# Layer-1 PSUM bank assignment and its PE/Activation handshake in a raw-semaphore DLRM tower

A Trainium2 kernel in raw Bass, reviewed for correctness before it was run.

## The reference

~~~python
import numpy as np
import jax
import jax.numpy as jnp
def _softmax(x, axis=-1):
    return jax.nn.softmax(x, axis=axis)
def _gelu(x):
    return jax.nn.gelu(x, approximate=True)
def _silu(x):
    return jax.nn.silu(x)
def _sigmoid(x):
    return jax.nn.sigmoid(x)
def _layernorm(x, axis=-1, eps=1e-05):
    m = jnp.mean(x, axis=axis, keepdims=True)
    v = jnp.var(x, axis=axis, keepdims=True)
    return (x - m) / jnp.sqrt(v + eps)
def _scatter_add(tgt, idx, src, axis=0):
    return tgt.at[idx].add(src)
def _segment_sum(src, seg, n):
    return jax.ops.segment_sum(src, seg, n)
kernel_name = 'mk_dlrm_tower_d1_rec_r8_887ed9'
def setup_inputs(seed: int=0):
    np.random.seed(seed)
    _w = jnp.asarray
    def _rec_inputs():
        import jax
        import jax.numpy as jnp
        _tk = jax.random.key(seed)
        ids = jnp.stack([jax.random.randint(jax.random.fold_in(_tk, 200 + f), (2048,), 0, v, jnp.int32) for f, v in enumerate([1250, 125000, 12500, 1000, 12500, 12500, 12500, 1000, 1250, 1000, 1000, 1000, 12500, 1000, 1250, 1000, 12500, 1000, 12500, 12500, 1250, 1000, 1000, 12500, 1000, 1000])], axis=1)
        tbl_0 = 0.05 * jax.random.normal(jax.random.fold_in(_tk, 500 + 0), (1250, 128), jnp.float32)
        tbl_1 = 0.05 * jax.random.normal(jax.random.fold_in(_tk, 500 + 1), (125000, 128), jnp.float32)
        tbl_2 = 0.05 * jax.random.normal(jax.random.fold_in(_tk, 500 + 2), (12500, 128), jnp.float32)
        tbl_3 = 0.05 * jax.random.normal(jax.random.fold_in(_tk, 500 + 3), (1000, 128), jnp.float32)
        tbl_4 = 0.05 * jax.random.normal(jax.random.fold_in(_tk, 500 + 4), (12500, 128), jnp.float32)
        tbl_5 = 0.05 * jax.random.normal(jax.random.fold_in(_tk, 500 + 5), (12500, 128), jnp.float32)
        tbl_6 = 0.05 * jax.random.normal(jax.random.fold_in(_tk, 500 + 6), (12500, 128), jnp.float32)
        tbl_7 = 0.05 * jax.random.normal(jax.random.fold_in(_tk, 500 + 7), (1000, 128), jnp.float32)
        tbl_8 = 0.05 * jax.random.normal(jax.random.fold_in(_tk, 500 + 8), (1250, 128), jnp.float32)
        tbl_9 = 0.05 * jax.random.normal(jax.random.fold_in(_tk, 500 + 9), (1000, 128), jnp.float32)
        tbl_10 = 0.05 * jax.random.normal(jax.random.fold_in(_tk, 500 + 10), (1000, 128), jnp.float32)
        tbl_11 = 0.05 * jax.random.normal(jax.random.fold_in(_tk, 500 + 11), (1000, 128), jnp.float32)
        tbl_12 = 0.05 * jax.random.normal(jax.random.fold_in(_tk, 500 + 12), (12500, 128), jnp.float32)
        tbl_13 = 0.05 * jax.random.normal(jax.random.fold_in(_tk, 500 + 13), (1000, 128), jnp.float32)
        tbl_14 = 0.05 * jax.random.normal(jax.random.fold_in(_tk, 500 + 14), (1250, 128), jnp.float32)
        tbl_15 = 0.05 * jax.random.normal(jax.random.fold_in(_tk, 500 + 15), (1000, 128), jnp.float32)
        tbl_16 = 0.05 * jax.random.normal(jax.random.fold_in(_tk, 500 + 16), (12500, 128), jnp.float32)
        tbl_17 = 0.05 * jax.random.normal(jax.random.fold_in(_tk, 500 + 17), (1000, 128), jnp.float32)
        tbl_18 = 0.05 * jax.random.normal(jax.random.fold_in(_tk, 500 + 18), (12500, 128), jnp.float32)
        tbl_19 = 0.05 * jax.random.normal(jax.random.fold_in(_tk, 500 + 19), (12500, 128), jnp.float32)
        tbl_20 = 0.05 * jax.random.normal(jax.random.fold_in(_tk, 500 + 20), (1250, 128), jnp.float32)
        tbl_21 = 0.05 * jax.random.normal(jax.random.fold_in(_tk, 500 + 21), (1000, 128), jnp.float32)
        tbl_22 = 0.05 * jax.random.normal(jax.random.fold_in(_tk, 500 + 22), (1000, 128), jnp.float32)
        tbl_23 = 0.05 * jax.random.normal(jax.random.fold_in(_tk, 500 + 23), (12500, 128), jnp.float32)
        tbl_24 = 0.05 * jax.random.normal(jax.random.fold_in(_tk, 500 + 24), (1000, 128), jnp.float32)
        tbl_25 = 0.05 * jax.random.normal(jax.random.fold_in(_tk, 500 + 25), (1000, 128), jnp.float32)
        _rk = jax.random.fold_in(_tk, 7)
        r_dense_features = -0.000520686 + 1.00062 * jax.random.normal(jax.random.fold_in(_rk, 101), (2048, 128), jnp.float32)
        W_top1 = 0.0405887 * jax.random.normal(jax.random.fold_in(_tk, 801), (607, 512), jnp.float32)
        W_top2 = 0.0441942 * jax.random.normal(jax.random.fold_in(_tk, 802), (512, 256), jnp.float32)
        W_top3 = 0.0625 * jax.random.normal(jax.random.fold_in(_tk, 803), (256, 1), jnp.float32)
        b_top1 = jnp.zeros((512,), jnp.float32)
        b_top2 = jnp.zeros((256,), jnp.float32)
        return (r_dense_features, ids, tbl_0, tbl_1, tbl_2, tbl_3, tbl_4, tbl_5, tbl_6, tbl_7, tbl_8, tbl_9, tbl_10, tbl_11, tbl_12, tbl_13, tbl_14, tbl_15, tbl_16, tbl_17, tbl_18, tbl_19, tbl_20, tbl_21, tbl_22, tbl_23, tbl_24, tbl_25, W_top1, b_top1, W_top2, b_top2, W_top3)
    r_dense_features, ids, tbl_0, tbl_1, tbl_2, tbl_3, tbl_4, tbl_5, tbl_6, tbl_7, tbl_8, tbl_9, tbl_10, tbl_11, tbl_12, tbl_13, tbl_14, tbl_15, tbl_16, tbl_17, tbl_18, tbl_19, tbl_20, tbl_21, tbl_22, tbl_23, tbl_24, tbl_25, W_top1, b_top1, W_top2, b_top2, W_top3 = _rec_inputs()
    def _L0_rec_setup():
        import jax, jax.numpy as jnp
        import numpy as np
        NUM_SPARSE = 26
        EMBED_DIM = 128
        BATCH = 2048
        key = jax.random.key(seed)
        k1, k2 = jax.random.split(key)
        dense_features = jax.random.normal(k1, (BATCH, EMBED_DIM), dtype=jnp.float32)
        sparse_features = jax.random.normal(k2, (BATCH, NUM_SPARSE, EMBED_DIM), dtype=jnp.float32)
        return {'dense_features': dense_features, 'sparse_features': sparse_features}
    _L0_rec_all = _L0_rec_setup()
    _L0_rec_in = {k: v for k, v in _L0_rec_all.items() if k in ()}
    del _L0_rec_all
    return {'r_dense_features': r_dense_features, 'ids': ids, 'tbl_0': tbl_0, 'tbl_1': tbl_1, 'tbl_2': tbl_2, 'tbl_3': tbl_3, 'tbl_4': tbl_4, 'tbl_5': tbl_5, 'tbl_6': tbl_6, 'tbl_7': tbl_7, 'tbl_8': tbl_8, 'tbl_9': tbl_9, 'tbl_10': tbl_10, 'tbl_11': tbl_11, 'tbl_12': tbl_12, 'tbl_13': tbl_13, 'tbl_14': tbl_14, 'tbl_15': tbl_15, 'tbl_16': tbl_16, 'tbl_17': tbl_17, 'tbl_18': tbl_18, 'tbl_19': tbl_19, 'tbl_20': tbl_20, 'tbl_21': tbl_21, 'tbl_22': tbl_22, 'tbl_23': tbl_23, 'tbl_24': tbl_24, 'tbl_25': tbl_25, 'W_top1': W_top1, 'b_top1': b_top1, 'W_top2': W_top2, 'b_top2': b_top2, 'W_top3': W_top3}
def reference(r_dense_features, ids, tbl_0, tbl_1, tbl_2, tbl_3, tbl_4, tbl_5, tbl_6, tbl_7, tbl_8, tbl_9, tbl_10, tbl_11, tbl_12, tbl_13, tbl_14, tbl_15, tbl_16, tbl_17, tbl_18, tbl_19, tbl_20, tbl_21, tbl_22, tbl_23, tbl_24, tbl_25, W_top1, b_top1, W_top2, b_top2, W_top3):
    import jax
    import jax.numpy as jnp
    def _L0_rec_ref(dense_features, sparse_features):
        import jax, jax.numpy as jnp
        import numpy as np
        NUM_SPARSE = 26
        EMBED_DIM = 128
        BATCH = 2048
        F = NUM_SPARSE + 1
        combined = jnp.concatenate([dense_features[:, None, :], sparse_features], axis=1)
        interactions = jnp.einsum('bfd,bgd->bfg', combined, combined)
        iu, ju = jnp.triu_indices(F, k=1)
        interactions_flat = interactions[:, iu, ju]
        return jnp.concatenate([dense_features, interactions_flat], axis=1)
    e = jnp.stack([tbl_0[ids[:, 0]], tbl_1[ids[:, 1]], tbl_2[ids[:, 2]], tbl_3[ids[:, 3]], tbl_4[ids[:, 4]], tbl_5[ids[:, 5]], tbl_6[ids[:, 6]], tbl_7[ids[:, 7]], tbl_8[ids[:, 8]], tbl_9[ids[:, 9]], tbl_10[ids[:, 10]], tbl_11[ids[:, 11]], tbl_12[ids[:, 12]], tbl_13[ids[:, 13]], tbl_14[ids[:, 14]], tbl_15[ids[:, 15]], tbl_16[ids[:, 16]], tbl_17[ids[:, 17]], tbl_18[ids[:, 18]], tbl_19[ids[:, 19]], tbl_20[ids[:, 20]], tbl_21[ids[:, 21]], tbl_22[ids[:, 22]], tbl_23[ids[:, 23]], tbl_24[ids[:, 24]], tbl_25[ids[:, 25]]], axis=1)
    z = _L0_rec_ref(r_dense_features, e)
    z = z.reshape(z.shape[0], -1)
    h = jnp.concatenate([z, r_dense_features], axis=1)
    h = jnp.maximum(h @ W_top1 + b_top1, 0.0)
    h = jnp.maximum(h @ W_top2 + b_top2, 0.0)
    y = h @ W_top3
    return y
_drawn_inputs = setup_inputs
def setup_inputs(seed=0):
    import zlib
    import numpy as np
    out = dict(_drawn_inputs(seed))
    spreads = {'b_top1': (0.0, 0.1), 'b_top2': (0.0, 0.1)}
    factors = {}
    for name, (base, spread) in spreads.items():
        noise = np.random.default_rng([zlib.crc32(name.encode()), seed]).standard_normal(out[name].shape)
        drawn = base * np.exp(spread * noise) if base else spread * noise
        out[name] = jnp.asarray(drawn.astype(out[name].dtype))
    for name, factor in factors.items():
        out[name] = (out[name] * factor).astype(out[name].dtype)
    return out
~~~

## The kernel before

This version failed with a data race:

~~~text
PsumBankConflict: PSUM bank conflict (core 0): Activation READ(ps_m0) and the earlier PE WRITE(ps_m0) both use PSUM bank 6, partitions 0-31, and nothing orders them: the earlier instruction is PE instruction #520 and engine Activation is only synchronized with PE instructions through #508. Two engines may not access one 2048-byte PSUM bank within the same 32-partition quadrant at the same time, reads included and whether or not their bytes overlap (here partitions 0-127 on PE and 0-127 on Activation): the bank is one single-ported RAM per partition and the hardware does not arbitrate. On trn2 the NEFF runs to completion and NRT reports TRAINIUM_NC_ERROR_TYPE_PSUM_COLLISION (NRT_EXEC_COMPLETED_WITH_ERR, code 1004), a colliding read can return corrupted data and a colliding Activation or DVE write is mostly dropped; measured for every pairing of a PE write, an Activation read or write and a DVE read or write in one block, clean across quadrants and across banks. Order the two with a semaphore wait, or put them on different banks. (neuron-cc's scheduler fences such pairs, in a pass concourse does not run; Tile serializes the accesses to each PSUM bank.)
Prior Instruction I-1963 :  PE Matmult out=[dt.float32@ps_m0_set+256:[[512, 128], [1, 256]]] in=[dt.float32r@x_hi_set+512:[[1024, 117], [1, 256]], dt.float32r@w1_lo_set+1152:[[2048, 117], [1, 128]]] start_tensor_calc=False stop_tensor_calc=True tile_size=(128, 128) tile_position=(0, 0)  update:S[l1_done]++1
[cut]
~~~

~~~python
from contextlib import ExitStack
import concourse.bass as bass
import numpy as np
from concourse import mybir
BATCH, FIELDS, DIM = 2048, 26, 128
FEATURES = FIELDS + 1
SMALL_ROWS = 1000
ONEHOT = [3, 7, 9, 10, 11, 13, 15, 17, 21, 22]
GATHER = [f for f in range(FIELDS) if f not in ONEHOT]
SLOTS = [0] + [1 + f for f in GATHER] + [1 + f for f in ONEHOT]
HALF = 128
BLOCK = 2 * HALF
BLOCKS = BATCH // BLOCK
HALVES = 2 * BLOCKS
SHIFTS = FEATURES // 2
PAIR_F = 9
PAIR_CHUNKS = FEATURES // PAIR_F
PAIR_ROWS = PAIR_F * SHIFTS
N1, N2 = 512, 256
QUAD, QROWS = 4, 32
GROUP_COLS = 64
PCOLS = 2 * FEATURES
TB = 2 * QROWS
def build_tower(nc, dense_t, dense_e, gather_ids, onehot_ids, tables, small_tables, row_numbers,
                identity, w1_pairs, w1_dense, b1, w2, b2, w3, out):
    f32, f32r, i32 = mybir.dt.float32, mybir.dt.float32r, mybir.dt.int32
    ALU, ACT = mybir.AluOpType, mybir.ActivationFunctionType
    NG, NO = len(GATHER), len(ONEHOT)
    GROUP = 4
    GROUPS = [(s, min(GROUP, NG - s)) for s in range(0, NG, GROUP)]
    NGR = len(GROUPS)
    TCHUNKS = 8
    TPART = SMALL_ROWS // TCHUNKS
    UNITS = [range(k, min(k + 2, NO)) for k in range(0, NO, 2)]
    NU = len(UNITS)
    SLOTS_OH = 3
    PART = TCHUNKS // 2
    IDS = 6
    BANK_ROWS = 8
    FILLS = QROWS // BANK_ROWS
    WRAP = FEATURES + SHIFTS
    EW = HALF * FEATURES
    BANDS = [(f, f + PAIR_F) for f in range(0, FEATURES, PAIR_F)]
    WRAPPED = len(BANDS)
    XCHUNKS = PAIR_CHUNKS + 1
    X_ORDER = (PAIR_CHUNKS, *range(PAIR_CHUNKS))
    K1, K2 = N1 // 128, N2 // 128
    LAST = BLOCKS - 1
    scratch = nc.dram_tensor("interaction_scratch", (FEATURES, WRAP, QUAD, TB), f32,
                             kind="Internal").ap()
    ctx = ExitStack()
    with ctx:
        def sb(name, shape, dt=f32):
            return ctx.enter_context(nc.sbuf_tensor(name, shape, dt))
        def sem(name):
            return ctx.enter_context(nc.semaphore(name))
        ident = sb("ident", [128, 128])
        rownum = sb("rownum", [TPART, TCHUNKS])
        idx = sb("idx", [128, HALVES * NG], i32)
        oh_ids = sb("oh_ids", [128, IDS, BLOCK], i32)
        rows = [sb(f"rows{e}", [128, NG, DIM]) for e in range(2)]
        emb = [sb(f"emb{e}", [128, EW]) for e in range(2)]
        tbl = [sb(f"tbl_{p}", [TPART, NO, TCHUNKS, DIM], f32r) for p in ("hi", "lo")]
        onehot = [sb(f"onehot{s}", [TPART, TCHUNKS, BLOCK], f32r) for s in range(SLOTS_OH)]
        dense = sb("dense", [128, BLOCK])
        inter = sb("inter", [128, PCOLS, TB])
        x = sb("x", [128, XCHUNKS, BLOCK])
        xr = [sb(f"x_{p}", [128, XCHUNKS, BLOCK], f32r) for p in ("hi", "lo")]
        w1r = [sb(f"w1_{p}", [128, XCHUNKS, N1], f32r) for p in ("hi", "lo")]
        w2r = [sb(f"w2_{p}", [128, K1, N2], f32r) for p in ("hi", "lo")]
        w3s = sb("w3s", [128, K2])
        b1s = sb("b1s", [128, K1])
        b2s = sb("b2s", [128, K2])
        h = sb("h", [128, 4, BLOCK])
        h1 = h[:, 0:2, :]
        h2 = h[:, 2:4, :]
        h1r = [sb(f"h1_{p}", [128, K1, BLOCK], f32r) for p in ("hi", "lo")]
        yrow = sb("yrow", [1, BLOCK])
        stage = [t[:, :, :].rearrange("p c b -> p (c b)") for t in (x, h)]
        flat = inter[:, :, :].rearrange("p g t -> p (g t)")
        stage += [flat[:, 1024 * s:1024 * (s + 1)] for s in range(2)]
        def pb(name):
            return ctx.enter_context(nc.psum_tensor(name, [128, 512], f32))
        ps_t = [pb(f"ps_t{b}") for b in range(2)]
        ps_o = [pb(f"ps_o{b}") for b in range(2)]
        ps_g = [pb(f"ps_g{b}") for b in range(2)]
        ps_m = [pb(f"ps_m{b}") for b in range(2)]
        last_l1 = [p[:, 0:BLOCK] for p in (*ps_o, *ps_t)]
        last_l2 = [p[:, 0:BLOCK] for p in ps_g]
        rownum_loaded = sem("rownum_loaded")
        ident_loaded = sem("ident_loaded")
        w3_biases_loaded = sem("w3_biases_loaded")
        stage_loaded = [sem(f"stage_loaded{s}") for s in range(len(stage))]
        idx_loaded = [sem(f"idx_loaded{s}") for s in range(2)]
        ids_loaded = [sem(f"ids_loaded{s}") for s in range(IDS)]
        dense_loaded = sem("dense_loaded")
        gathered = [[sem(f"gathered{e}_{g}") for g in range(NGR)] for e in range(2)]
        stage_hi = sem("stage_hi")
        stage_split = sem("stage_split")
        w1_dense_added = sem("w1_dense_added")
        onehot_ready = sem("onehot_ready")
        onehot_used = sem("onehot_used")
        onehot_placed = sem("onehot_placed")
        dense_placed = sem("dense_placed")
        transposed = sem("transposed")
        rows_placed = sem("rows_placed")
        gram_done = sem("gram_done")
        gram_copied = sem("gram_copied")
        inter_stored = [sem(f"inter_stored{b}") for b in range(WRAPPED + 1)]
        last_stored = [sem(f"last_stored{b}") for b in range(WRAPPED + 1)]
        x_loaded = [sem(f"x_loaded{c}") for c in range(XCHUNKS)]
        x_hi = sem("x_hi")
        x_split = sem("x_split")
        l1_done = sem("l1_done")
        h1_ready = sem("h1_ready")
        h1_split = sem("h1_split")
        l2_done = sem("l2_done")
        h2_ready = sem("h2_ready")
        l3_done = sem("l3_done")
        y_copied = sem("y_copied")
        y_stored = sem("y_stored")
        def wait(eng, s, value):
            if value > 0:
                eng.wait_ge(s, value)
        items = [(small_tables[k].rearrange("(p c) d -> p (c d)", c=TCHUNKS), TPART, TCHUNKS * DIM)
                 for k in range(NO)]
        items += [(w1_pairs[:, 0:2, :].rearrange("p c n -> p (c n)"), PAIR_ROWS, 2 * N1),
                  (w1_pairs[:, 2, :], PAIR_ROWS, N1),
                  (w1_dense.rearrange("p c n -> p (c n)"), 128, 2 * N1),
                  (w2.rearrange("p c n -> p (c n)"), 128, K1 * N2)]
        ITEMS = len(items)
        DENSE_ITEM = NO + 2
        def slot_of(n):
            return n % 4 if n < NO else (n - NO) % 2
        def users(n):
            return [m for m in range(n + 1) if slot_of(m) == slot_of(n)]
        def split_of(n):
            if n < NO:
                parts = [t[:, n, :, :].rearrange("p c d -> p (c d)") for t in tbl]
            elif n == NO:
                parts = [t[0:PAIR_ROWS, 0:2, :].rearrange("p c n -> p (c n)") for t in w1r]
            elif n == NO + 1:
                parts = [t[0:PAIR_ROWS, 2, :] for t in w1r]
            elif n == DENSE_ITEM:
                parts = [t[:, PAIR_CHUNKS, :] for t in w1r]
            else:
                parts = [t[:, :, :].rearrange("p c n -> p (c n)") for t in w2r]
            return (N1 if n in (NO + 1, DENSE_ITEM) else 1024, *parts)
        block = ctx.enter_context(nc.Block())
        def store_band(eng, i, b, quads, stored):
            f0, f1 = BANDS[b]
            g1 = min(f1 + SHIFTS, FEATURES)
            eng.wait_ge(gram_copied, 2 * FILLS * (i + 1))
            for q in quads:
                c, s = divmod(q, 2)
                p, col = GROUP_COLS * c + FEATURES * s, FEATURES * s
                eng.dma_start(scratch[f0:f1, f0 + 1:g1, q, :],
                              inter[p + f0:p + f1, col + f0 + 1:col + g1, :]).then_inc(stored[b], 16)
        def store_wrapped(eng, i, quads, stored):
            f0 = SHIFTS + 1
            eng.wait_ge(gram_copied, 2 * FILLS * (i + 1))
            for q in quads:
                c, s = divmod(q, 2)
                p, col = GROUP_COLS * c + FEATURES * s, FEATURES * s
                eng.dma_start(scratch[f0:FEATURES, FEATURES:WRAP, q, :],
                              inter[p + f0:p + FEATURES, col:col + SHIFTS, :]).then_inc(stored[WRAPPED], 16)
        def load_stage(eng, n):
            src, r, w = items[n]
            if len(users(n)) > 1:
                eng.wait_ge(stage_split, users(n)[-2] + 1)
            for p0, p1 in ((0, 112), (112, r)):
                eng.dma_start(stage[slot_of(n)][p0:p1, 0:w], src[p0:p1, :]
                             ).then_inc(stage_loaded[slot_of(n)], 16)
        def load_x(eng, i, c):
            for b in (c, WRAPPED) if c > 0 else (c,):
                if i == LAST and b >= 2:
                    eng.wait_ge(last_stored[b], 16 * QUAD)
                else:
                    eng.wait_ge(inter_stored[b], 16 * QUAD * (i + 1))
            src = bass.AP(tensor=scratch.tensor, offset=(PAIR_F * c * (WRAP + 1) + 1) * BLOCK,
                          ap=[[BLOCK, SHIFTS], [(WRAP + 1) * BLOCK, PAIR_F], [1, BLOCK]])
            eng.dma_start(x[0:PAIR_ROWS, c, :], src).then_inc(x_loaded[c], 16)
        @block.sync
        def _(sp):
            def load_ids(n):
                wait(sp, onehot_ready, 2 * (n - IDS + 1))
                i, k = divmod(n, NO)
                src = onehot_ids[i][:, BLOCK * k:BLOCK * (k + 1)]
                sp.dma_start(oh_ids[:, n % IDS, :], src.to_broadcast([128, BLOCK])
                             ).then_inc(ids_loaded[n % IDS], 16)
            def load_dense(i):
                wait(sp, dense_placed, 2 * i)
                sp.dma_start(dense[:, :], dense_e[i]).then_inc(dense_loaded, 16)
            def load_x_dense(i):
                wait(sp, x_split, XCHUNKS * i)
                if i == 0:
                    sp.wait_ge(stage_split, DENSE_ITEM + 1)
                sp.dma_start(x[:, PAIR_CHUNKS, :], dense_t[i]).then_inc(x_loaded[PAIR_CHUNKS], 16)
            def turn_interactions(i):
                load_x_dense(i)
                for b in range(len(BANDS)):
                    store_band(sp, i, b, range(QUAD), inter_stored)
                store_wrapped(sp, i, range(QUAD), inter_stored)
                load_ids(NO * (i + 1) + NO - 1)
                for c in range(PAIR_CHUNKS):
                    load_x(sp, i, c)
            def store_y(m):
                sp.wait_ge(y_copied, m + 1)
                sp.dma_start(out[m:m + 1, :], yrow[:, :]).then_inc(y_stored, 16)
            def load_idx(s, c0, c1):
                sp.dma_start(idx[:, c0:c1], gather_ids[:, c0:c1]).then_inc(idx_loaded[s], 16)
            load_idx(0, 0, 2 * NG)
            load_ids(0)
            sp.dma_start(rownum[:, :], row_numbers).then_inc(rownum_loaded, 16)
            load_ids(1)
            load_stage(sp, 2)
            load_ids(2)
            sp.dma_start(ident[:, :], identity).then_inc(ident_loaded, 16)
            load_stage(sp, 3)
            load_ids(3)
            load_dense(0)
            load_ids(4)
            load_ids(5)
            load_stage(sp, 4)
            load_ids(6)
            load_idx(1, 2 * NG, HALVES * NG)
            for n in range(5, NO):
                load_stage(sp, n)
                load_ids(n + 2)
            load_dense(1)
            for n in range(NO, ITEMS):
                load_stage(sp, n)
                load_ids(n + 2)
            for dst, src in ((w3s, w3), (b1s, b1), (b2s, b2)):
                sp.dma_start(dst[:, :], src).then_inc(w3_biases_loaded, 16)
            for n in range(ITEMS + 2, 2 * NO - 1):
                load_ids(n)
            for i in range(1, BLOCKS):
                turn_interactions(i - 1)
                if i < LAST:
                    load_dense(i + 1)
                    for n in range(NO * (i + 1), NO * (i + 2) - 1):
                        load_ids(n)
                if i >= 2:
                    store_y(i - 2)
            load_x_dense(LAST)
            for b in range(2):
                store_band(sp, LAST, b, range(0, 2), inter_stored)
            for c in range(PAIR_CHUNKS):
                load_x(sp, LAST, c)
            store_y(LAST - 1)
            store_y(LAST)
            sp.wait_ge(y_stored, 16 * BLOCKS)
        @block.gpsimd
        def _(pool):
            for hh in range(HALVES):
                e = hh % 2
                if e == 0 and hh < 4:
                    pool.wait_ge(idx_loaded[hh // 2], 16)
                for g, (s, n) in enumerate(GROUPS):
                    wait(pool, transposed, NGR * (hh - 2) + g + 1)
                    for k in range(s, s + n):
                        pool.indirect_dma_start(
                            rows[e][:, k, :], None, tables[k],
                            bass.IndirectOffsetOnAxis(ap=idx[:, NG * hh + k:NG * hh + k + 1], axis=0),
                        ).then_inc(gathered[e][g], 16)
            store_wrapped(pool, LAST, range(QUAD), last_stored)
            store_band(pool, LAST, 2, range(QUAD), last_stored)
        @block.tensor
        def _(pe):
            def lookup(i, k):
                n, u = NO * i + k, NU * i + k // 2
                if i == 0:
                    pe.wait_ge(stage_split, k + 1)
                if k % 2 == 0:
                    wait(pe, onehot_placed, 2 * (u - 1))
                o = ps_o[u % 2][:, BLOCK * (k % 2):BLOCK * (k % 2 + 1)]
                for c in range(TCHUNKS):
                    if c % PART == 0:
                        pe.wait_ge(onehot_ready, 2 * n + c // PART + 1)
                    for p in range(2):
                        mm = pe.matmul(o, tbl[p][:, k, c, :], onehot[n % SLOTS_OH][:, c, :],
                                       start=(c + p == 0), stop=(c == TCHUNKS - 1 and p == 1))
                    if c % PART == PART - 1:
                        mm.then_inc(onehot_used, 1)
            def transposes(hh, g):
                e, (s, n) = hh % 2, GROUPS[g]
                q = NGR * hh + g
                pe.wait_ge(gathered[e][g], 16 * n * (hh // 2 + 1))
                wait(pe, rows_placed, q - 1)
                for k in range(n):
                    mm = pe.transpose(ps_t[q % 2][:, 128 * k:128 * (k + 1)], rows[e][:, s + k, :],
                                      ident[:, :])
                mm.then_inc(transposed, 1)
            def grams(hh):
                i, e = divmod(hh, 2)
                pe.wait_ge(rows_placed, NGR * (hh + 1))
                pe.wait_ge(onehot_placed, 2 * NU * (i + 1))
                pe.wait_ge(dense_placed, hh + 1)
                for b in range(FILLS):
                    n = FILLS * hh + b
                    wait(pe, gram_copied, n - 1)
                    for u in range(BANK_ROWS):
                        for c in range(2):
                            a = (2 * QROWS * c + 2 * (BANK_ROWS * b + u)) * FEATURES
                            mm = pe.matmul(ps_g[n % 2][GROUP_COLS * c:GROUP_COLS * c + PCOLS, PCOLS * u:PCOLS * (u + 1)],
                                           emb[e][:, a:a + PCOLS], emb[e][:, a:a + PCOLS],
                                           start=True, stop=True, tile_position=(0, GROUP_COLS * c))
                    mm.then_inc(gram_done, 1)
            def split_products(o, w, v, chunks, n, m=None):
                terms = [(c, a, b) for c in chunks for a, b in ((0, 0), (0, 1), (1, 0))]
                for t, (c, a, b) in enumerate(terms):
                    if m is not None and (a, b) == (0, 0):
                        pe.wait_ge(x_split, XCHUNKS * m + X_ORDER.index(c) + 1)
                    r = PAIR_ROWS if w is w1r and c < PAIR_CHUNKS else 128
                    mm = pe.matmul(o, w[a][0:r, c, 128 * n:128 * (n + 1)], v[b][0:r, c, :],
                                   start=(t == 0), stop=(t == len(terms) - 1))
                return mm
            def layer1(m, n):
                if n == 0:
                    wait(pe, h2_ready, K2 * m)
                    pe.wait_ge(stage_split, DENSE_ITEM + 1)
                if n == 2:
                    wait(pe, y_copied, m)
                o = ps_m[n // 2][:, BLOCK * (n % 2):BLOCK * (n % 2 + 1)]
                split_products(o, w1r, xr, X_ORDER, n, m if n == 0 else None).then_inc(l1_done, 1)
            def layer2(m, n):
                if n == 0:
                    pe.wait_ge(stage_split, ITEMS)
                    pe.wait_ge(h1_split, K1 * (m + 1))
                o = ps_m[0][:, BLOCK * n:BLOCK * (n + 1)]
                split_products(o, w2r, h1r, range(K1), n).then_inc(l2_done, 1)
            def layer3(m):
                if m == LAST:
                    pe.wait_ge(y_copied, m)
                for c in range(K2):
                    pe.wait_ge(h2_ready, K2 * m + c + 1)
                    mm = pe.matmul(ps_m[1][0:1, 0:BLOCK], w3s[:, c:c + 1], h2[:, c, :],
                                   start=(c == 0), stop=(c == K2 - 1))
                mm.then_inc(l3_done, 1)
            def last_layer1(chunks):
                for c in chunks:
                    k = X_ORDER.index(c)
                    if k == 0:
                        pe.wait_ge(rows_placed, NGR * HALVES)
                        pe.wait_ge(onehot_placed, 2 * NU * BLOCKS)
                    r = PAIR_ROWS if c < PAIR_CHUNKS else 128
                    pe.wait_ge(x_hi, XCHUNKS * LAST + k + 1)
                    for n in range(K1):
                        for a in range(2):
                            pe.matmul(last_l1[n], w1r[a][0:r, c, 128 * n:128 * (n + 1)], xr[0][0:r, c, :],
                                      start=(k + a == 0), stop=False)
                    pe.wait_ge(x_split, XCHUNKS * LAST + k + 1)
                    for n in range(K1):
                        mm = pe.matmul(last_l1[n], w1r[0][0:r, c, 128 * n:128 * (n + 1)], xr[1][0:r, c, :],
                                       start=False, stop=(k == XCHUNKS - 1))
                        if k == XCHUNKS - 1:
                            mm.then_inc(l1_done, 1)
            def last_layer2():
                pe.wait_ge(gram_copied, FILLS * HALVES)
                for c in range(K1):
                    pe.wait_ge(h1_ready, 2 * (K1 * LAST + c + 1))
                    for n in range(K2):
                        for a in range(2):
                            pe.matmul(last_l2[n], w2r[a][:, c, 128 * n:128 * (n + 1)], h1r[0][:, c, :],
                                      start=(c + a == 0), stop=False)
                    pe.wait_ge(h1_split, K1 * LAST + c + 1)
                    for n in range(K2):
                        mm = pe.matmul(last_l2[n], w2r[0][:, c, 128 * n:128 * (n + 1)], h1r[1][:, c, :],
                                       start=False, stop=(c == K1 - 1))
                        if c == K1 - 1:
                            mm.then_inc(l2_done, 1)
            def first_body():
                lookup(0, 0)
                lookup(0, 1)
                pe.wait_ge(ident_loaded, 16)
                transposes(0, 0)
                lookup(0, 2)
                lookup(0, 3)
                transposes(0, 1)
                lookup(0, 4)
                lookup(0, 5)
                transposes(0, 2)
                lookup(0, 6)
                transposes(0, 3)
                lookup(0, 7)
                transposes(1, 0)
                lookup(0, 8)
                transposes(1, 1)
                lookup(0, 9)
                transposes(1, 2)
                transposes(1, 3)
                grams(0)
                grams(1)
            def lookups(i):
                for u in range(NU):
                    lookup(i, 2 * u)
                    lookup(i, 2 * u + 1)
                    if u < NGR:
                        transposes(2 * i, u)
            def body(i):
                a, b, m = 2 * i, 2 * i + 1, i - 1
                lookups(i)
                layer1(m, 0)
                layer1(m, 1)
                transposes(b, 0)
                layer1(m, 2)
                layer1(m, 3)
                transposes(b, 1)
                grams(a)
                transposes(b, 2)
                layer2(m, 0)
                transposes(b, 3)
                layer2(m, 1)
                grams(b)
                layer3(m)
            def last_body():
                a, b, m = 2 * LAST, 2 * LAST + 1, LAST - 1
                lookups(LAST)
                layer1(m, 0)
                layer1(m, 1)
                transposes(b, 0)
                layer1(m, 2)
                layer1(m, 3)
                transposes(b, 1)
                grams(a)
                transposes(b, 2)
                transposes(b, 3)
                grams(b)
                layer2(m, 0)
                layer2(m, 1)
            first_body()
            pe.wait_ge(w3_biases_loaded, 16 * 3)
            for i in range(1, LAST):
                body(i)
            last_body()
            last_layer1([PAIR_CHUNKS])
            layer3(LAST - 1)
            last_layer1(range(PAIR_CHUNKS))
            last_layer2()
            layer3(LAST)
        @block.scalar
        def _(act):
            def split_hi(n):
                w, hi, lo = split_of(n)
                s = slot_of(n)
                act.wait_ge(stage_loaded[s], 32 * len(users(n)))
                if n == DENSE_ITEM:
                    act.wait_ge(w1_dense_added, 1)
                nc.scalar.activation(hi, stage[s][0:items[n][1], 0:w], ACT.Copy).then_inc(stage_hi, 1)
            def emb_view(e):
                return emb[e][:, :].rearrange("d (r f) -> d r f", f=FEATURES)
            def place_onehot(i, u):
                n = len(UNITS[u])
                act.wait_ge(onehot_used, 2 * (NO * i + 2 * u + n))
                f = 1 + NG + 2 * u
                for e in range(2):
                    if u == 0:
                        wait(act, gram_done, FILLS * (2 * i - 1 + e))
                    src = ps_o[(NU * i + u) % 2][:, 0:BLOCK * n].rearrange(
                        "d (k e r) -> d e k r", k=n, e=2)[:, e, :, :]
                    dst = emb_view(e)[:, :, f:f + n].rearrange("d r k -> d k r")
                    nc.scalar.activation(dst, src, ACT.Copy).then_inc(onehot_placed, 1)
            def place_dense(i):
                act.wait_ge(dense_loaded, 16 * (i + 1))
                for e in range(2):
                    wait(act, gram_done, FILLS * (2 * i - 1 + e))
                    nc.scalar.activation(emb_view(e)[:, :, 0], dense[:, HALF * e:HALF * (e + 1)], ACT.Copy
                                         ).then_inc(dense_placed, 1)
            def place_rows(hh, g):
                if g == 0:
                    wait(act, gram_done, FILLS * (hh - 1))
                s, n = GROUPS[g]
                q = NGR * hh + g
                act.wait_ge(transposed, q + 1)
                src = ps_t[q % 2][:, 0:128 * n].rearrange("d (k r) -> d r k", r=128)
                nc.scalar.activation(emb_view(hh % 2)[:, :, 1 + s:1 + s + n], src, ACT.Copy
                                     ).then_inc(rows_placed, 1)
            def copy_grams(hh):
                i, e = divmod(hh, 2)
                if e == 0:
                    for stored in inter_stored:
                        wait(act, stored, 16 * QUAD * i)
                    if i == 0:
                        act.wait_ge(stage_split, NO)
                for b in range(FILLS):
                    n = FILLS * hh + b
                    act.wait_ge(gram_done, n + 1)
                    src = ps_g[n % 2][:, 0:BANK_ROWS * PCOLS].rearrange("p (t g) -> p g t", g=PCOLS)
                    t = QROWS * e + BANK_ROWS * b
                    nc.scalar.activation(inter[:, :, t:t + BANK_ROWS], src, ACT.Copy).then_inc(gram_copied, 1)
            def split_x_hi(m, chunks):
                for c in chunks:
                    r = 128 if c == PAIR_CHUNKS else PAIR_ROWS
                    act.wait_ge(x_loaded[c], 16 * (m + 1))
                    if c == PAIR_CHUNKS:
                        wait(act, l1_done, K1 * m)
                    nc.scalar.activation(xr[0][0:r, c, :], x[0:r, c, :], ACT.Copy).then_inc(x_hi, 1)
            def relu1(m, n, src):
                wait(act, h1_split, K1 * m + n - 1)
                if n == 0:
                    wait(act, l2_done, K2 * m)
                if m + n == 0:
                    act.wait_ge(stage_split, ITEMS)
                nc.scalar.activation(h1[:, n % 2, :], src, ACT.Relu, bias=b1s[:, n:n + 1]
                                     ).then_inc(h1_ready, 1)
                nc.scalar.activation(h1r[0][:, n, :], src, ACT.Relu, bias=b1s[:, n:n + 1]
                                     ).then_inc(h1_ready, 1)
            def relus1(m, bank):
                for n in (2 * bank, 2 * bank + 1):
                    act.wait_ge(l1_done, K1 * m + n + 1)
                    relu1(m, n, ps_m[bank][:, BLOCK * (n % 2):BLOCK * (n % 2 + 1)])
            def relus2(m):
                wait(act, l3_done, m)
                act.wait_ge(l2_done, K2 * (m + 1))
                for n in range(K2):
                    nc.scalar.activation(h2[:, n, :], ps_m[0][:, BLOCK * n:BLOCK * (n + 1)],
                                         ACT.Relu, bias=b2s[:, n:n + 1]).then_inc(h2_ready, 1)
            def copy_y(m):
                act.wait_ge(l3_done, m + 1)
                wait(act, y_stored, 16 * m)
                nc.scalar.activation(yrow[:, :], ps_m[1][0:1, 0:BLOCK], ACT.Copy).then_inc(y_copied, 1)
            def first_body():
                load_stage(act, 0)
                load_stage(act, 1)
                for k in range(4):
                    split_hi(k)
                place_onehot(0, 0)
                place_rows(0, 0)
                place_dense(0)
                split_hi(4)
                split_hi(5)
                place_onehot(0, 1)
                place_rows(0, 1)
                split_hi(6)
                split_hi(7)
                place_onehot(0, 2)
                place_rows(0, 2)
                split_hi(8)
                split_hi(9)
                place_rows(0, 3)
                place_onehot(0, 3)
                place_rows(1, 0)
                split_hi(NO)
                place_rows(1, 1)
                split_hi(NO + 1)
                place_onehot(0, 4)
                place_rows(1, 2)
                place_rows(1, 3)
                copy_grams(0)
                split_hi(DENSE_ITEM)
                copy_grams(1)
                split_hi(DENSE_ITEM + 1)
            def place_lookups(i):
                for u in range(NU):
                    place_onehot(i, u)
                    if u < NGR:
                        place_rows(2 * i, u)
                    if u == 0:
                        place_dense(i)
                        if i > 1:
                            copy_y(i - 2)
                    if u == NGR - 1:
                        split_x_hi(i - 1, X_ORDER)
            def body(i):
                a, b, m = 2 * i, 2 * i + 1, i - 1
                place_lookups(i)
                relus1(m, 0)
                place_rows(b, 0)
                relus1(m, 1)
                place_rows(b, 1)
                copy_grams(a)
                place_rows(b, 2)
                place_rows(b, 3)
                relus2(m)
                copy_grams(b)
            def last_body():
                a, b, m = 2 * LAST, 2 * LAST + 1, LAST - 1
                place_lookups(LAST)
                relus1(m, 0)
                place_rows(b, 0)
                relus1(m, 1)
                place_rows(b, 1)
                split_x_hi(LAST, X_ORDER[:1])
                copy_grams(a)
                place_rows(b, 2)
                place_rows(b, 3)
                copy_grams(b)
                for b in range(2):
                    store_band(act, LAST, b, range(2, QUAD), inter_stored)
                relus2(m)
                copy_y(m)
            def last_relus():
                split_x_hi(LAST, X_ORDER[1:])
                for n in range(K1):
                    act.wait_ge(l1_done, K1 * LAST + n + 1)
                    relu1(LAST, n, last_l1[n])
                act.wait_ge(l3_done, LAST)
                for n in range(K2):
                    act.wait_ge(l2_done, K2 * LAST + n + 1)
                    nc.scalar.activation(h2[:, n, :], last_l2[n], ACT.Relu, bias=b2s[:, n:n + 1]
                                         ).then_inc(h2_ready, 1)
            first_body()
            act.wait_ge(w3_biases_loaded, 16 * 3)
            for i in range(1, LAST):
                body(i)
            last_body()
            last_relus()
            copy_y(LAST)
        @block.vector
        def _(dve):
            def split_lo(n):
                r = items[n][1]
                w, hi, lo = split_of(n)
                s = stage[slot_of(n)]
                dve.wait_ge(stage_hi, n + 1)
                nc.vector.tensor_tensor(lo, s[0:r, 0:w], hi.bitcast(f32), ALU.subtract
                                        ).then_inc(stage_split, 1)
            def add_dense_weights():
                s = stage[slot_of(DENSE_ITEM)]
                dve.wait_ge(stage_loaded[slot_of(DENSE_ITEM)], 32 * len(users(DENSE_ITEM)))
                nc.vector.tensor_tensor(s[:, 0:N1], s[:, 0:N1], s[:, N1:2 * N1], ALU.add
                                        ).then_inc(w1_dense_added, 1)
            def make_onehot(n):
                dve.wait_ge(ids_loaded[n % IDS], 16 * (n // IDS + 1))
                for c in range(TCHUNKS):
                    if c % PART == 0:
                        wait(dve, onehot_used, 2 * (n - SLOTS_OH) + c // PART + 1)
                    op = nc.vector.tensor_scalar(onehot[n % SLOTS_OH][:, c, :], oh_ids[0:TPART, n % IDS, :],
                                                 rownum[:, c:c + 1], None, ALU.is_equal)
                    if c % PART == PART - 1:
                        op.then_inc(onehot_ready, 1)
            def split_x_lo(m, places):
                for k in places:
                    c = X_ORDER[k]
                    r = 128 if c == PAIR_CHUNKS else PAIR_ROWS
                    dve.wait_ge(x_hi, XCHUNKS * m + k + 1)
                    nc.vector.tensor_tensor(xr[1][0:r, c, :], x[0:r, c, :],
                                            xr[0][0:r, c, :].bitcast(f32), ALU.subtract
                                            ).then_inc(x_split, 1)
            def split_h1_lo(m, chunks):
                for n in chunks:
                    dve.wait_ge(h1_ready, 2 * (K1 * m + n + 1))
                    nc.vector.tensor_tensor(h1r[1][:, n, :], h1[:, n % 2, :],
                                            h1r[0][:, n, :].bitcast(f32), ALU.subtract
                                            ).then_inc(h1_split, 1)
            for b in range(2):
                nc.vector.memset(ps_g[b][:, :], 0.0)
            dve.wait_ge(rownum_loaded, 16)
            make_onehot(0)
            for k in range(NO):
                if k + 1 < NO:
                    make_onehot(k + 1)
                split_lo(k)
            make_onehot(NO)
            split_lo(NO)
            make_onehot(NO + 1)
            split_lo(NO + 1)
            add_dense_weights()
            make_onehot(NO + 2)
            split_lo(DENSE_ITEM)
            for i in range(1, BLOCKS):
                n = NO * i
                make_onehot(n + 3)
                if i == 1:
                    split_lo(DENSE_ITEM + 1)
                make_onehot(n + 4)
                for k in range(5, NO):
                    make_onehot(n + k)
                split_x_lo(i - 1, range(XCHUNKS))
                if i < LAST:
                    make_onehot(n + NO)
                split_h1_lo(i - 1, (0, 1))
                split_h1_lo(i - 1, (2, 3))
                if i < LAST:
                    make_onehot(n + NO + 1)
                    make_onehot(n + NO + 2)
            split_x_lo(LAST, range(XCHUNKS))
            split_h1_lo(LAST, range(K1))
def kernel(**inputs):
    import concourse.bacc as bacc
    from concourse.bass_utils import run_bass_kernel_spmd
    a = {k: np.asarray(v) for k, v in inputs.items()}
    order = np.arange(BLOCK).reshape(2, 2, 2, QROWS).transpose(2, 0, 3, 1).reshape(-1)
    ids = a["ids"].reshape(BLOCKS, BLOCK, FIELDS)[:, order, :]
    gather_ids = ids[..., GATHER].reshape(BLOCKS, 2, HALF, len(GATHER)).transpose(2, 0, 1, 3).reshape(
        HALF, HALVES * len(GATHER))
    onehot_ids = ids[..., ONEHOT].transpose(0, 2, 1)
    dense_t = a["r_dense_features"].reshape(BLOCKS, BLOCK, DIM).transpose(0, 2, 1)
    w1 = a["W_top1"]
    row_of, n = {}, DIM
    for f in range(FEATURES):
        for g in range(f + 1, FEATURES):
            row_of[f, g] = n
            n += 1
    pairs = [row_of[tuple(sorted((SLOTS[f], SLOTS[(f + k) % FEATURES])))]
             for c in range(PAIR_CHUNKS) for k in range(1, SHIFTS + 1)
             for f in range(PAIR_F * c, PAIR_F * (c + 1))]
    w1_pairs = w1[pairs].reshape(PAIR_CHUNKS, PAIR_ROWS, N1).transpose(1, 0, 2)
    w1_dense = np.stack([w1[:DIM], w1[n:]], axis=1)
    named = {
        "dense_t": dense_t,
        "dense_e": dense_t[:, :, order],
        "gather_ids": gather_ids,
        "onehot_ids": onehot_ids.reshape(BLOCKS, 1, len(ONEHOT) * BLOCK),
        "tables": [a[f"tbl_{f}"] for f in GATHER],
        "small_tables": [a[f"tbl_{f}"] for f in ONEHOT],
        "row_numbers": np.arange(SMALL_ROWS, dtype=np.float32).reshape(SMALL_ROWS // 8, 8),
        "identity": np.eye(128, dtype=np.float32),
        "w1_pairs": w1_pairs,
        "w1_dense": w1_dense,
        "b1": a["b_top1"].reshape(N1 // 128, 128).T,
        "w2": a["W_top2"].reshape(N1 // 128, 128, N2).transpose(1, 0, 2),
        "b2": a["b_top2"].reshape(N2 // 128, 128).T,
        "w3": a["W_top3"].reshape(N2 // 128, 128).T,
    }
    nc = bacc.Bacc("TRN2", target_bir_lowering=False, num_devices=1, dynamic_dma_scratch_size=4096)
    arrays = {}
    def declare(name, array):
        array = np.ascontiguousarray(array)
        arrays[name] = array
        return nc.dram_tensor(name, array.shape, mybir.dt.from_np(array.dtype), kind="ExternalInput").ap()
    args = {}
    for name, v in named.items():
        args[name] = ([declare(f"{name}_{n}", t) for n, t in enumerate(v)] if isinstance(v, list)
                      else declare(name, v))
    args["out"] = nc.dram_tensor("out", (BLOCKS, BLOCK), mybir.dt.float32, kind="ExternalOutput").ap()
    build_tower(nc, **args)
    result = run_bass_kernel_spmd(nc, [arrays], core_ids=[0])
    return result.results[0]["out"].reshape(BATCH, 1)
~~~

## The change

The first top-MLP layer produces four 128-row output groups per block, and Activation should start on each group as soon as it is finished, while the tensor engine computes the next. Groups now alternate between the two `ps_m` banks, so the bank being drained is never the bank being filled. Before a bank is used for its second group, the tensor engine waits on `h1_ready` until Activation has finished reading that bank's first group. The wait that protects the layer-3 output bank moves to group 1, which is now the first to touch `ps_m[1]`.

~~~diff
--- before.py
+++ after.py
@@ -319,11 +319,13 @@
             def layer1(m, n):
                 if n == 0:
                     wait(pe, h2_ready, K2 * m)
                     pe.wait_ge(stage_split, DENSE_ITEM + 1)
-                if n == 2:
+                if n == 1:
                     wait(pe, y_copied, m)
-                o = ps_m[n // 2][:, BLOCK * (n % 2):BLOCK * (n % 2 + 1)]
+                if n >= 2:
+                    pe.wait_ge(h1_ready, 2 * (K1 * m + n - 1))
+                o = ps_m[n % 2][:, BLOCK * (n // 2):BLOCK * (n // 2 + 1)]
                 split_products(o, w1r, xr, X_ORDER, n, m if n == 0 else None).then_inc(l1_done, 1)
             def layer2(m, n):
                 if n == 0:
                     pe.wait_ge(stage_split, ITEMS)
@@ -505,12 +507,12 @@
                 nc.scalar.activation(h1[:, n % 2, :], src, ACT.Relu, bias=b1s[:, n:n + 1]
                                      ).then_inc(h1_ready, 1)
                 nc.scalar.activation(h1r[0][:, n, :], src, ACT.Relu, bias=b1s[:, n:n + 1]
                                      ).then_inc(h1_ready, 1)
-            def relus1(m, bank):
-                for n in (2 * bank, 2 * bank + 1):
+            def relus1(m, pair):
+                for n in pair:
                     act.wait_ge(l1_done, K1 * m + n + 1)
-                    relu1(m, n, ps_m[bank][:, BLOCK * (n % 2):BLOCK * (n % 2 + 1)])
+                    relu1(m, n, ps_m[n % 2][:, BLOCK * (n // 2):BLOCK * (n // 2 + 1)])
             def relus2(m):
                 wait(act, l3_done, m)
                 act.wait_ge(l2_done, K2 * (m + 1))
                 for n in range(K2):
@@ -564,11 +566,11 @@
                         split_x_hi(i - 1, X_ORDER)
             def body(i):
                 a, b, m = 2 * i, 2 * i + 1, i - 1
                 place_lookups(i)
-                relus1(m, 0)
+                relus1(m, (0, 1))
                 place_rows(b, 0)
-                relus1(m, 1)
+                relus1(m, (2, 3))
                 place_rows(b, 1)
                 copy_grams(a)
                 place_rows(b, 2)
                 place_rows(b, 3)
@@ -576,11 +578,11 @@
                 copy_grams(b)
             def last_body():
                 a, b, m = 2 * LAST, 2 * LAST + 1, LAST - 1
                 place_lookups(LAST)
-                relus1(m, 0)
+                relus1(m, (0, 1))
                 place_rows(b, 0)
-                relus1(m, 1)
+                relus1(m, (2, 3))
                 place_rows(b, 1)
                 split_x_hi(LAST, X_ORDER[:1])
                 copy_grams(a)
                 place_rows(b, 2)
~~~

## The check

The check is the build for the chip, then a run in the instruction-level simulator with its race detector on. The run must end, and the outputs must be finite and agree with the reference within bounds. The ways it can end:

A. it passes
B. a data race: two accesses to the same memory (SBUF, PSUM or DRAM) that nothing orders, a PSUM bank conflict among them
C. a semaphore race: a wait that different increments can meet, or an increment or clear that is not ordered with a wait and can change what the wait sees
D. deadlock or hang: instructions wait on each other for ever, whether the build finds the cycle, the simulator stops, or the run times out
E. NaN or inf turns up in an output or on the way
F. wrong values: finite, but they differ from the reference by more than the check allows
G. a read of memory that was never written or still holds another tile's data, or an access out of bounds
H. the build refuses the kernel: no space, an operand or instruction that the hardware rules do not allow, or a check of the builder such as low-precision accumulation
I. the chip stops the program with an error

## The review, before the run

The highest risk is the pair of `ps_m` banks, shared by PE writes (layers 1, 2 and 3) and Activation reads.

**Layer 1 against its relus.** `o = ps_m[n % 2][:, BLOCK * (n // 2):...]` sends groups 0 and 2 to bank 0, and groups 1 and 3 to bank 1. `relus1` reads with the same index expression.
- Group 1 fills bank 1 while relu 0 reads bank 0, so the reported conflict is gone.
- Group 2 waits for `h1_ready >= 2*(4m+1)`. `relu1` increments twice per group, and both of its activations read PSUM, so this count means both reads of group 0 are complete.
- Group 3 waits for `2*(4m+2)`, so both reads of group 1 are complete.
- Relu 2 (bank 0) overlaps only group 3 (bank 1).

**Entering and leaving the banks.**
- Bank 0, group 0: `wait(pe, h2_ready, K2 * m)` covers `relus2(m-1)`.
- Bank 1, group 1: `wait(pe, y_copied, m)` covers `copy_y(m-1)`, which runs in `place_lookups(m+1)` before `relus1`. The move from `n == 2` to `n == 1` is needed and present.
- `layer2(m, 0)` waits for `h1_split >= 4(m+1)`, which follows all eight relu reads of the trip. `relus2` waits for both layer-2 groups before reading bank 0.
- `layer3(m)` waits on `h2_ready`, which comes after every relu read of bank 1.

**Accumulation bits.** The second group's `start=True` clears the bits of the whole bank (the Trainium skill, "PSUM — Partial Sum Buffer"). The first group in that bank is closed and already read. The two layer-2 groups in bank 0 are sequential, and clearing bits leaves data in place.

**Deadlock from the new waits.**
- PE at group 2 needs relu 0. That needs `place_lookups(i)`, `l1_done >= 4m+1`, `l2_done >= 2m` and `h1_split >= 4m-1`.
- The lookups and even-half transposes precede layer 1 on PE, and the last two counts come from the previous trip.
- Relu 1 needs `l1_done >= 4m+2`, and PE issues group 1 with no wait on the current trip's relus.
- At m=0, relu 0 also needs `stage_split >= 14`. DVE reaches `split_lo(DENSE_ITEM + 1)` after `make_onehot(13)`, independent of layer 1.
- Relu 2 needs `h1_split >= 4m+1`. DVE first runs `make_onehot(n + NO)`, whose slot was freed by lookup (i,7) and whose ids SP loads without needing layer 1.

**Code the earlier run never reached.**
- `h1` has two slots; `h1_split >= K1*m+n-1` covers the reader of group n-2.
- `h1r` reuse is guarded by `l2_done >= K2*m`.
- `xr` reuse is guarded by `l1_done >= K1*m` at the first chunk.
- `x` and scratch reuse are guarded by `x_split >= XCHUNKS*i` on SP. Activation and Pool stores in the last block come after `split_x_hi(LAST-1)` observed the loads.
- The last block puts four layer-1 groups in four banks (`ps_o`, `ps_t`) and two layer-2 groups in two (`ps_g`), after `rows_placed`, `onehot_placed` and `gram_copied` totals. Each relu reads a bank PE has left.
- `inter_stored[0]` and `[1]` in the last block get two increments of 16 from SP and two from Activation; the reader waits for the full 512.
- `yrow`: `y_stored >= 16*m` precedes each overwrite. SP stores y for LAST-1 before the final copy needs it.

**Semaphores.** `h1_ready` is incremented only by Activation, in order; `l1_done` only by PE. No wait can be met by a different increment.

**Layout and numerics.** Column halves still hold 256 fp32 each, within a 2 KiB bank. The `order` permutation and scratch position c·128+s·64+e·32+r restore batch order, and `pairs` matches the k-major `load_x` pattern. The arithmetic is unchanged: three-term fp32r splits with fp32 accumulation.

The place deserving the least trust is the last-block tail (`last_layer1`, `last_relus`, Pool stores), because the earlier run stopped long before it. Its counts close on paper.

Chances: A 0.90, B 0.04, C 0.01, D 0.02, E 0.005, F 0.015, G 0.005, H 0.004, I 0.001.

Forecast: A.

## The result

The version passed the check. It also gave the right result on a Trainium2 chip.

## Why

**What the earlier failure pins down.** The earlier report names PE instruction #520 and says Activation was synchronised only through #508. Counting PE compute instructions reproduces both numbers.
- The first body issues 160 lookup matmuls, 32 transposes and 128 gram matmuls, 320 in all.
- `lookups(1)` adds 160 matmuls and 16 transposes, reaching 496.
- `layer1(0, 0)` adds 4 chunks times 3 terms, ending at 508. `layer1(0, 1)` ends at 520.

So Activation had seen group 0 finish and was reading it. PE's write of group 1, through #520, goes into the other half of the same bank, at `ps_m0_set+256`, and nothing ordered Activation's read after it. Disjoint columns do not help, since the report says the bank is one single-ported RAM per partition.

**Groups 0 and 1.** `ps_m[n % 2]` puts group 1 in bank 1 while `relu1` for group 0 reads bank 0. `relus1` uses the same expression, so reads and writes agree. Changing only one side would have read another group's columns.

**Groups 2 and 3.** These return to a used bank, and `pe.wait_ge(h1_ready, 2 * (K1 * m + n - 1))` orders them. `relu1` reads PSUM twice and increments each time.
- Group 2 waits for 8m + 2, the count after both reads of group 0.
- Group 3 waits for 8m + 4, the count after both reads of group 1.

Between group 1 and group 2 PE runs only `transposes(b, 0)`, whose waits say nothing of the relus, so these waits carry the order. Dropping the factor 2 would break it. At m = 0, group 2 would wait for 1 and leave the second read open. From m = 1 on, 4m + 1 would already be met by earlier blocks. This slip was not run.

**Layer-3 output in bank 1.** Group 1 is now the first writer after `copy_y(m - 1)`, and `wait(pe, y_copied, m)` moved with it. A second chain also exists. In `place_lookups`, `copy_y(i - 2)` precedes `split_x_hi(i - 1, X_ORDER)` on Activation. Group 0 waits for `x_split`, which DVE raises only after `x_hi`. The moved wait states the order directly. Whether leaving it at `n == 2` would have failed was not run.

**Layer 2 in bank 0.** `layer2(m, 0)` waits for `h1_split` at 4(m + 1). DVE raises that only after `h1_ready` shows all eight relu reads. `relus2` waits for both layer-2 groups before its first read.

**No cycle from the new waits.** On PE the order is group 0, group 1, `transposes(b, 0)`, group 2. On Activation it is `place_lookups(i)`, relus 0 and 1, `place_rows(b, 0)`, relus 2 and 3.
- PE at group 2 waits for relu 0, which needs group 0 and counts from earlier work.
- Relu 1 needs group 1, which PE issued before it could block at group 2.
- Relu 2 needs `split_h1_lo` of group 0 on DVE. The `make_onehot(n + NO)` before it needs a slot that lookup 7 of the same trip freed.

Putting the wait on group 1 for a relu that needs group 1 would have closed a cycle. This too was not run.

**What is not settled.** The pass and the right chip result show that the whole schedule held in those runs. No run removes one wait at a time, so which waits are strictly needed rests on reading the code. The last block's tail was not changed, and the pass is the first run shown that covers it.

## On a chip

A simulator pass leaves open the real timing of the engines; here the version also gave the right result on a Trainium2 chip, which covers the timings of that run. The Trainium skill ("PSUM — Partial Sum Buffer") says colliding reads can return wrong data near the edge of the overlap even without the error, so what carries over to other timings is the order set by the waits in the code.

## The review in hindsight

The forecast of A was right. The deciding step was counting both PSUM reads of `relu1` against the new wait: "`relu1` increments twice per group, and both of its activations read PSUM, so this count means both reads of group 0 are complete." The second was the check that "PE issues group 1 with no wait on the current trip's relus", which rules out the cycle the new waits might have formed.

One statement went too far. Of the `y_copied` wait the review says "The move from `n == 2` to `n == 1` is needed and present." It did not look for another path. `place_lookups` runs `copy_y(i - 2)` before `split_x_hi(i - 1, X_ORDER)`, and group 0 waits on `x_split`, which follows `x_hi`. The move makes the order explicit, but the printed code does not show that it is strictly needed.

The review could also have tied the old failure to the exact pair of groups by counting PE instructions to 508 and 520.

## What to carry to other kernels

When one engine drains a PSUM bank while another fills the next output, order them by bank and not by column range: alternate banks between consecutive outputs, then wait on the reader before a bank comes round again. Count every read of the bank that the reader makes, and set the wait to the count after the last one. When outputs move to other banks, recheck each older wait that guarded a bank's first write, and confirm that the reader the new wait depends on needs nothing the waiting engine has yet to issue.
